# A change to a kernel

A Trainium2 kernel in raw Bass. Each change is traced through the code before it is run; then its result is given, and at the end why.

## The inputs

The reference program's inputs, by name, type and shape:

~~~text
L0_attn_x: float32 [32, 256, 128]
L0_attn_w_qkv: float32 [384, 128]
L0_attn_b_qkv: float32 [384]
L0_attn_w1_write: float32 [64, 128]
L0_attn_w2_write: float32 [64, 128]
L0_attn_w1_read: float32 [64, 128]
L0_attn_w2_read: float32 [64, 128]
L0_attn_w_out: float32 [128, 128]
L0_attn_b_out: float32 [128]
L0_attn_decay_logits: float32 [16]
L0_attn_bias_scale: float32 [16]
L0_ffn_Wg: float32 [128, 8]
L0_ffn_W1: float32 [8, 128, 256]
L0_ffn_W2: float32 [8, 128, 256]
L0_ffn_W3: float32 [8, 256, 128]
L0_c: float32 [32, 128]
L0_wmod: float32 [128, 768]
~~~

## The kernel

This version passes the check below. Parts that the changes do not touch are left out, as marked.

~~~python
import concourse.bass as bass
from concourse import mybir
from contextlib import ExitStack
fp32 = mybir.dt.float32
f32r = mybir.dt.float32r
bf16 = mybir.dt.bfloat16
i32 = mybir.dt.int32
u32 = mybir.dt.uint32
ALU = mybir.AluOpType
ACT = mybir.ActivationFunctionType
AX = mybir.AxisListType
P = 128
NB, T, D = 32, 256, 128
H, DH, PD = 16, 8, 4
NT = T // P
E, HF = 8, 256
NS, NM, NR = 6, 14, 6
COMP_K = ((0, 3, 0), (3, 2, 1), (5, 1, 2))
COMP_Q = ((0, 3, 0), (3, 2, 0), (5, 1, 0))
CAP = NB * T + P
ROW = D + 2
# ... lines 22 to 28 stand in the diff
SCALE = float(DH) ** -0.5
EPS = 1e-5
MASK = -1e30
class Signal:
    def __init__(self, sem, per):
        self.sem, self.per = sem, per
def wait(eng, signal, batch, k=None):
    value = batch * signal.per + (signal.per if k is None else k)
    if not isinstance(value, int) or value > 0:
        eng.wait_ge(signal.sem, value)
def settle(eng, settled):
    eng.sem_inc(settled, 1)
JOBS = [
# ... lines 42 to 51 left out
def span(start, count):
    return slice(start, start + count) if isinstance(start, int) else bass.ds(start, count)
# ... lines 54 to 77 left out
def build(nc, x, w_qkv, b_qkv, w1_write, w2_write, w1_read, w2_read, w_out, b_out,
          decay_logits, bias_scale, Wg, W1, W2, W3, c, wmod, out):
    with ExitStack() as whole:
        def sb(stack, name, shape, dt=fp32):
            return stack.enter_context(nc.sbuf_tensor(name, shape, dt))
        held = []
        def sem(name):
            held.append(nc.alloc_semaphore(name=name))
            return held[-1]
        def release(mark):
            with nc.Block() as block:
                @block.gpsimd
                def _(pool):
                    nc.clear_and_free_semaphores(held[mark:])
            del held[mark:]
        def signal(name, per=1):
            return Signal(sem(name), per)
        x_all = sb(whole, "x_all", [P, NB * NT * D])
        run = sb(whole, "run", [P, E], bf16)
# ... lines 97 to 110 stand in the diff
        w_outT = a("w_outT", [P, P])
        bias_kq = a("bias_kq", [P, 2])
        gate_bias = a("gate_bias", [P, NB])
# ... lines 114 to 116 left out
        decay = a("decay", [P, H, P])
        line_decay = a("line_decay", [6 * H, 2, P])
        line_scale = a("line_scale", [P, 2 * NT, H])
        iota8 = a("iota8", [P, E])
# ... lines 121 to 127 stand in the diff
        QI = [a(f"QI{n}", [P, H, T], bf16) for n in range(2)]
        VP = [a(f"VP{n}", [P, NT, H, 32]) for n in range(2)]
        mark = len(held)
        setup(nc, ExitStack(), sem, sb, locals())
        release(mark)
        attend(nc, whole, attention, sb, sem, signal, locals())
        attention.close()
        release(mark)
        experts(nc, whole, sb, sem, signal, locals())
def setup(nc, stack, sem, sb, v):
    x, mod, ident = v["x"], v["mod"], v["ident"]
    w_proj, decay = v["w_proj"], v["decay"]
    with stack:
# ... lines 141 to 158 left out
        tA = stack.enter_context(nc.psum_tensor("tA", [P, 512], fp32))
# ... lines 160 to 167 left out
        gates_ok, rows_ok, columns_ok, out_bias_ok = sem("gates_ok"), sem("rows_ok"), sem("columns_ok"), sem("out_bias_ok")
        xd = x.rearrange("b (t p) d -> p (b t) d", p=P)
        with nc.Block() as block:
            @block.sync
            def _(sp):
                sp.dma_start(wq_raw[:], v["w_qkv"].rearrange("(m p) d -> p m d", p=P)).then_inc(ld_w, 16)
                for n, w in enumerate(("w1_write", "w1_read", "w2_write", "w2_read")):
                    sp.dma_start(wl_raw[:, n, :], v[w]).then_inc(ld_w, 16)
                sp.dma_start(wo_raw[:], v["w_out"]).then_inc(ld_w, 16)
# ... lines 177 to 182 stand in the diff
                n = [0]
                def step(ins):
                    ins.then_inc(pool_step, 1)
                    n[0] += 1
                    pool.wait_ge(pool_step, n[0])
                step(nc.gpsimd.memset(ident[:], 0.0))
                nc.gpsimd.affine_select(out=ident[:], in_=ident[:], compare_op=ALU.not_equal, fill=1.0, base=0,
                                        pattern=[[-1, P]], channel_multiplier=1).then_inc(ident_ok, 1)
# ... lines 191 to 202 left out
                nc.gpsimd.iota(no_i[:], pattern=[[1, TILES]], base=0, channel_multiplier=0)
                nc.gpsimd.memset(tri0[:], 1.0)
                step(nc.gpsimd.iota(ec_i[:], pattern=[[CAP, E]], base=0, channel_multiplier=1))
                nc.gpsimd.tensor_copy(v["ebase"][:], eb_i[:])
                nc.gpsimd.tensor_copy(v["ecol"][:], ec_i[:])
                nc.gpsimd.tensor_copy(v["tile_no"][:], no_i[:])
                step(nc.gpsimd.affine_select(out=tri1[:], in_=tri0[:], compare_op=ALU.is_gt, fill=0.0, base=0,
# ... lines 210 to 217 stand in the diff
                nc.gpsimd.tensor_copy(v["causal"][:], mask1[:])
                nc.gpsimd.wait_ge(ident_ok, 1)
                step(nc.gpsimd.tensor_copy(v["identb"][:], ident[:]))
                step(nc.gpsimd.memset(zero_rows[:], 0.0))
                for par in range(2):
                    for kq, half in ((0, 1), (1, 0)):
                        main = v["kq_rows"][par][kq, 0:RAW0].rearrange("(s r) h t -> r h s t", s=NS)[DH:NM]
                        pool.dma_start(main.rearrange("r h s t -> (r h) s t")[:, :, half * P:half * P + P],
                                       zero_rows[0:6 * H].unsqueeze(1).broadcast_to([6 * H, NS, P])).then_inc(v["zeros_stored"], 16)
# ... lines 227 to 233 left out
                nc.gpsimd.affine_select(out=decay[:], in_=decay[:], compare_op=ALU.is_gt, fill=0.0, base=0,
                                        pattern=[[0, H], [1, P]], channel_multiplier=-1).then_inc(setup_done, 1)
                pool.wait_ge(setup_done, 1)
            @block.tensor
            def _(pe):
                pe.wait_ge(ident_ok, 1)
                pe.wait_ge(ld_c, 16 * 2)
                nc.tensor.transpose(tC[:, 256:256 + NB], c_raw[:], ident[0:NB, 0:NB]).then_inc(cT_ok, 1)
# ... lines 242 to 256 left out
                pe.wait_ge(silu_ok, 1)
                for m in range(6):
                    last = nc.tensor.matmul(tC[:, m * NB:(m + 1) * NB], wmod_sb[:, m * D:(m + 1) * D], silu_c[:],
# ... lines 260 to 268 stand in the diff
                act.dma_start(wmod_sb[:], v["wmod"]).then_inc(ld_c, 16)
                act.dma_start(logit[:], v["decay_logits"].rearrange("(a n) -> a n", a=1).broadcast_to([P, H])).then_inc(ld_d, 16)
                act.dma_start(bscale[:], v["bias_scale"].rearrange("(a n) -> a n", a=1).broadcast_to([P, H])).then_inc(ld_v, 16)
                act.dma_start(bias_qkv[:], v["b_qkv"].rearrange("(a n) -> a n", a=1).broadcast_to([P, 3 * D])).then_inc(ld_v, 16)
# ... lines 273 to 275 left out
                nc.scalar.activation(silu_c[:], tC[:, 256:256 + NB], ACT.Silu).then_inc(silu_ok, 1)
# ... lines 277 to 279 left out
                nc.scalar.activation(lz[:], ez[:], ACT.Ln, bias=1.0).then_inc(ln_ok, 1)
                act.wait_ge(arg_ok, 1)
                nc.scalar.activation(v["line_decay"][:], v["line_decay"][:], ACT.Exp, scale=line_log[:]).then_inc(act_step, 1)
# ... lines 283 to 292 stand in the diff
                def step(ins):
                    ins.then_inc(dve_step, 1)
                    n[0] += 1
                    dve.wait_ge(dve_step, n[0])
                for par in range(2):
                    nc.vector.memset(v["QF"][par][:].rearrange("p h t -> p (h t)").bitcast(u32), 0)
                dve.wait_ge(ld_d, 16)
                step(nc.vector.tensor_scalar(lam2[:], logit[:], -1.0, None, ALU.mult))
                nc.vector.tensor_tensor(az[:], logit[:], lam2[:], ALU.max).then_inc(az_ok, 1)
                nc.vector.memset(v["QI"][0][:].rearrange("p h t -> p (h t)").bitcast(u32), 0)
                dve.wait_ge(wT_ok, 1)
                by_dim = lambda t: t.rearrange("p (h d) -> p d h", d=DH)
                nc.vector.tensor_copy(w_proj[:, 0:P].rearrange("p (d h) -> p d h", d=DH), by_dim(tA[:, P:2 * P]))
                nc.vector.tensor_scalar(w_proj[:, P:2 * P].rearrange("p (d h) -> p d h", d=DH), by_dim(tA[:, 0:P]), SCALE, None, ALU.mult)
                nc.vector.tensor_copy(w_proj[:, 2 * P:3 * P], tA[:, 2 * P:3 * P])
# ... lines 308 to 319 left out
                nc.vector.tensor_copy(log_rep[:], ez[:].unsqueeze(1).broadcast_to([P, 6, H])).then_inc(az_ok, 1)
# ... lines 321 to 344 left out
def attend(nc, whole, stack, sb, sem, signal, v):
    x_all, mod, ident = v["x_all"], v["mod"], v["ident"]
    run, onesb, trib, xg, kq_rows = v["run"], v["onesb"], v["trib"], v["xg"], v["kq_rows"]
    w_proj, w_outT, bias_kq, decay = v["w_proj"], v["w_outT"], v["bias_kq"], v["decay"]
    causal, identb = v["causal"], v["identb"]
    KT2 = 2 * NT
    with stack.enter_context(ExitStack()):
        a = lambda name, shape, dt=fp32: sb(stack, name, shape, dt)
        KT, QF, QI, VP = v["KT"], v["QF"], v["QI"], v["VP"]
# ... lines 354 to 391 left out
        slot_f = a("slot_f", [P, NT, 2]); slot_i = a("slot_i", [P, NT, 2], i32)
        stage = [a(f"stage{n}", [P, NT, 2, ROW]) for n in range(2)]
        ps = lambda name, shape: stack.enter_context(nc.psum_tensor(name, shape, fp32))
        pre = ps("pre", [P, 2, 512])
        sc = ps("sc", [P, 2, 512])
# ... lines 397 to 402 stand in the diff
            sem(n) for n in ("sp_settled", "dve_settled", "pool_settled", "act_settled", "init"))
        stats, var, rstd, shift, normed = signal("stats", 2), signal("var"), signal("rstd"), signal("shift"), signal("normed")
        stats2, var2, rstd2, shift2, normed2 = (
            signal("stats2", 2), signal("var2"), signal("rstd2"), signal("shift2"), signal("normed2"))
        norm_step, norm_step2 = signal("norm_step", 2), signal("norm_step2", 2)
        outered, crossed, squares, sums, clamped = (signal(n) for n in ("outered", "crossed", "squares", "sums", "clamped"))
# ... lines 409 to 414 left out
        pre_ready, maxed = signal("pre_ready", 8), signal("maxed", 8)
# ... lines 416 to 418 left out
        inc_ready, weighed = signal("inc_ready", 8), signal("weighed", 8)
        sc_ready, added, exped, pv_ready = (signal(n, 8) for n in ("sc_ready", "added", "exped", "pv_ready"))
        head_out = signal("head_out", 2)
        recip = signal("recip", 2)
        route_step = signal("route_step", 8)
        gap_exp, probs, hot_added, slots_ready, run_added = (
# ... lines 425 to 430 stand in the diff
            .rearrange("p k (t x) -> p k t x", t=NT)[:, :, :, 0:triple].rearrange("p k t (r h) -> p k t r h", h=H)
        cross_last = flat[:, triple:13 * triple].rearrange("p (k x) -> p k x", k=2) \
            .rearrange("p k (t x) -> p k t x", t=NT)[:, :, :, 0:triple].rearrange("p k t (r h) -> p k t r h", h=H)
# ... lines 434 to 437 left out
        with nc.Block() as block:
            @block.sync
            def _(sp):
                def hold(signal, batch, k=None):
                    wait(sp, signal, batch, k)
# ... lines 443 to 449 left out
                def spread(dst, parts, kq, done):
                    for s0, count, part in COMP_K if kq == 0 else COMP_Q:
                        src = parts[:, part:part + 1].broadcast_to([parts.shape[0], count, parts.shape[2]]) if kq == 0 else parts[:, 0:count]
                        sp.dma_start(dst[:, s0:s0 + count], src).then_inc(done, 16)
# ... lines 454 to 463 left out
                def load_rows(jb, par, half):
# ... lines 465 to 470 left out
                    done = rows_loaded[half].sem
                    sp.dma_start(KT[par][0:TOP, heads, :], kq_rows[par][0, :, heads, :]).then_inc(done, 16)
                    sp.dma_start(QF[par][0:RAW0, heads, :], kq_rows[par][1, 0:RAW0, heads, :]).then_inc(done, 16)
                    sp.dma_start(QI[par][RAW0:TOP, heads, :], kq_rows[par][1, RAW0:TOP, heads, :]).then_inc(done, 16)
                def load_peaks(jb, par, half):
                    hold(used[f"max{half}"], jb)
                    sp.dma_start(QF[par][TOP:TOP + 3, 8 * half:8 * half + 8, :], peakT[half][:]).then_inc(peak_loaded[half].sem, 16)
# ... lines 478 to 489 left out
                        store_dims(b + 3, 1 - par)
                sp.wait_ge(v["mod_stored"], 16)
# ... lines 492 to 497 stand in the diff
                    wait(pe, weighed, b, p)
                    for n in range(2):
                        h = 2 * p + n
                        for t in range(NT):
                            blk = slice(t * P, (t + 1) * P)
                            last = nc.tensor.matmul(inc[:, n, t, :], KT[par][:, h, blk], QI[par][:, h, blk],
                                                    start=True, stop=True)
                    last.then_inc(inc_ready.sem, 1)
                def scores(b, par, p):
# ... lines 507 to 515 left out
                    last.then_inc(sc_ready.sem, 1)
                def prescores(b, par, p):
                    if p % 4 == 0:
                        wait(pe, rows_loaded[p // 4], b)
                    wait(pe, maxed, b, p)
# ... lines 521 to 526 left out
                    last.then_inc(pre_ready.sem, 1)
                def values_out(b, par, p):
# ... lines 529 to 533 left out
                    for n in range(2):
                        h = 2 * p + n
                        rows = slice(32 * (h % 4), 32 * (h % 4) + 32)
# ... lines 537 to 541 left out
                def job(n, b, par):
                    _, _, name, off, bk = JOBS[n]
# ... lines 544 to 641 left out
                def jobs(b, par, p, place):
                    for n, (slot, where, _, _, _) in enumerate(JOBS):
                        if (slot, where) == (p, place):
# ... lines 645 to 650 stand in the diff
                    for p in range(8):
                        if p == 0 and live(b) and not live(b - 1):
                            weigh(b, 0)
                        if live(b):
                            wait(dve, sc_ready, b, p + 1)
                            wait(dve, weighed, b, p + 1)
                            diag = sc[:, :, 0:512].rearrange("p n (t k) -> p n t k", t=2)[:, :, :, 0:P]
                            nc.vector.tensor_tensor(diag, diag, tt[p % 2][:], ALU.add).then_inc(added.sem, 1)
# ... lines 659 to 664 left out
                        if live(pb):
                            half, i = pp // 4, 2 * (pp % 4)
                            wait(dve, pre_ready, pb, pp + 1)
                            if pp % 4 == 0:
                                wait(dve, peak_step, pb - 1, 2 * half + 2)
                            nc.vector.reduce_max(peak[half][:, i:i + 2, 0:3],
                                                 pre[:, :, 0:3 * P].rearrange("p n (g k) -> p n g k", g=3), AX.X)\
                              .then_inc(maxed.sem, 1)
                            if pp % 4 == 3:
                                wait(dve, maxed, pb, 4 * half + 4)
                                nc.vector.reduce_max(peak[half][:, :, 3], peak[half][:, :, 1:3], AX.X).then_inc(peaked.sem, 1)
# ... lines 676 to 701 left out
                def extras(b, par, p):
# ... lines 703 to 736 left out
                    if p == 3 and live(b - 3):
                        jb, mine = b - 3, stage[1 - par]
# ... lines 739 to 772 left out
                    if p == 7 and live(b - 1):
# ... lines 774 to 776 left out
                        nc.vector.tensor_tensor(xs, bank[BANK["res"]][:, 0:T], xs, ALU.add).then_inc(used["res"].sem, 1)
# ... lines 778 to 780 left out
                        for t in range(NT):
                            nc.vector.bn_stats(st2[:, t, :], x_all[:, span(jb * T + t * D, D)]).then_inc(stats2.sem, 1)
# ... lines 783 to 788 left out
                def heads_norm(jb, half):
# ... lines 790 to 796 left out
                    nc.vector.tensor_tensor(
                        attn[:, :, 64 * half:64 * half + 64].rearrange("p t (q d) -> p t q d", d=DH), B[:, :, :, 0:DH],
                        rden[:].unsqueeze(3).broadcast_to([P, NT, 8, DH]), ALU.mult).then_inc(used[f"head{half}"].sem, 1)
                nc.vector.memset(three_halves[:], 1.5)
                for n in range(2):
# ... lines 802 to 807 stand in the diff
                    B = bank[BANK[name]]
                    wait(act, ready[name], jb)
                    done = used[name].sem
                    if name == "norm":
                        wait(act, ready["v"], jb - 2)
                        nc.scalar.activation(hT[par][:, 1:T + 1], B[:, 0:T], ACT.Identity, bias=mod[:, 0, one(jb)],
                                             scale=mod[:, 1, one(jb)]).then_inc(done, 1)
                    elif name == "kq":
# ... lines 816 to 819 left out
                        last.then_inc(done, 1)
                    elif name == "lineT":
                        wait(act, line_low, jb - 1)
                        nc.scalar.activation(line_val[:, 0:2 * T], B[0:6 * H, :], ACT.Copy).then_inc(done, 1)
                    elif name == "lines":
                        wait(act, outered, jb - 1)
                        nc.scalar.activation(lines[:], B[:, :].rearrange("p (t s i) -> p s t i", t=NT, s=4), ACT.Copy).then_inc(done, 1)
                    elif name == "v":
                        wait(act, pv_ready, jb - 2)
                        nc.scalar.activation(VP[par][:, :, :, 0:DH], B[:, 0:T].rearrange("p (t h d) -> p t h d", t=NT, d=DH),
                                             ACT.Copy).then_inc(done, 1)
                    elif name[:-1] == "max":
                        half = int(name[-1])
                        wait(act, peak_loaded[half], jb - 1)
                        nc.scalar.activation(peakT[half][:], B[0:24, 0:T], ACT.Copy, scale=-1.0).then_inc(done, 1)
                    elif name == "attnT":
                        nc.scalar.activation(attnT[:], B[:, 0:T], ACT.Copy).then_inc(done, 1)
                    elif name == "out":
                        wait(act, ready["res"], jb - 1)
                        nc.scalar.activation(yT[:], B[:, 0:T], ACT.Identity, bias=v["gate_bias"][:, one(jb)],
                                             scale=mod[:, 2, one(jb)]).then_inc(done, 1)
# ... lines 841 to 862 left out
                def body(b, par):
                    for p in range(8):
# ... lines 865 to 891 left out
                        if p == 3 and live(b + 3):
                            wait(act, used["kq"], b + 3)
                            wait(act, dims_stored, b + 2)
                            nc.scalar.activation(dim_part[:, 0], dim_val[:], ACT.Copy).then_inc(dim_high.sem, 1)
# ... lines 896 to 907 left out
                        if p == 6 and live(b + 3):
                            wait(act, dim_rested, b + 3)
                            nc.scalar.activation(dim_part[:, 1], dim_rest[:], ACT.Copy).then_inc(dim_mid.sem, 1)
                        if p == 7 and live(b + 4):
                            normalise(b + 4, shift, rs1, nb1, xhat, ready["norm"], normed)
                def normalise(jb, shift, rs, nb, xhat, read, done):
# ... lines 914 to 916 left out
                    for t in range(NT):
                        last = nc.scalar.activation(xhat[:, t, :], x_all[:, span(jb * T + t * D, D)], ACT.Identity,
                                                    bias=nb[:, t:t + 1], scale=rs[:, t:t + 1])
                    last.then_inc(done.sem, 1)
# ... lines 921 to 926 stand in the diff
                    for p in range(8):
                        if p == 0 and live(b + 2):
# ... lines 929 to 933 left out
                        if p == 1 and live(b + 2):
                            wait(pool, line_high, b + 2)
                            nc.gpsimd.tensor_tensor(line_rest[:], line_val[:], line_part[:, 0, :], ALU.subtract).then_inc(line_rested.sem, 1)
                        if p == 2 and live(b + 3):
                            crosses(b + 3)
                        if p == 3 and live(b + 2):
                            wait(pool, line_mid, b + 2)
                            nc.gpsimd.tensor_tensor(line_part[:, 2, :], line_rest[:], line_part[:, 1, :], ALU.subtract).then_inc(line_low.sem, 1)
# ... lines 942 to 946 left out
                        if p == 5 and live(b + 3):
                            wait(pool, dim_high, b + 3)
                            nc.gpsimd.tensor_tensor(dim_rest[:], dim_val[:], dim_part[:, 0], ALU.subtract).then_inc(dim_rested.sem, 1)
# ... lines 950 to 955 left out
                        if p == 7 and live(b + 3):
                            wait(pool, dim_mid, b + 3)
                            nc.gpsimd.tensor_tensor(dim_part[:, 2], dim_rest[:], dim_part[:, 1], ALU.subtract).then_inc(dim_low.sem, 1)
# ... lines 959 to 968 left out
                def split_peaks(jb, half):
                    wait(pool, peaked, jb, half + 1)
                    part = peak_part[half]
# ... lines 972 to 1024 left out
                def line_values(jb):
                    wait(pool, root_squared, jb)
                    a0, a1 = newton
                    nc.gpsimd.tensor_tensor(a1[:], a0[:], norm_half[:], ALU.mult).then_inc(newton_step.sem, 1)
# ... lines 1029 to 1032 left out
                    nc.gpsimd.tensor_tensor(a1[:], a0[:], root[:], ALU.mult).then_inc(newton_step.sem, 1)
                    wait(pool, newton_step, jb, 3)
                    nc.gpsimd.tensor_tensor(a0[:], a1[:], v["line_scale"][:], ALU.mult).then_inc(newton_step.sem, 1)
# ... lines 1036 to 1041 left out
                def decayed(jb):
                    wait(pool, used["lineT"], jb)
                    nc.gpsimd.tensor_tensor(
                        line_val[:, 2 * T:3 * T].rearrange("p (n k) -> p n k", n=2),
                        line_val[:, 0:2 * T].rearrange("p (n k) -> p n k", n=4)[:, 0:4:3, :],
                        v["line_decay"][:], ALU.mult).then_inc(line_decayed.sem, 1)
                pool.wait_ge(init, 1)
                iterations(pool, body)
# ... lines 1050 to 1077 stand in the diff
        silu = [a(f"silu{n}", [P, HF]) for n in range(2)]
        hid = [a(f"hid{n}", [P, HF]) for n in range(2)]
# ... lines 1080 to 1098 stand in the diff
        h_turned, h_kept = signal("h_turned", RING), signal("h_kept", RING)
        y_ready, y_scaled = signal("y_ready", RING), signal("y_scaled", RING)
# ... lines 1101 to 1107 stand in the diff
        def tiles(engine, body):
            body(0, RING)
            with engine.Fori(1, LAST) as i:
                body(i, RING)
            body(LAST, TILES % RING)
        def known(engine, table, count, most):
            _, values = nc.values_load_multi_w_load_instructions(
                table[0:1, count], engines=[engine], min_val=0, max_val=most,
                skip_runtime_bounds_check_because="the table is worked out from counts on the chip and bounded there")
            return values
        def quarter(c):
# ... lines 1119 to 1128 stand in the diff
            return not isinstance(i, int) or 0 <= i * RING + r < TILES
# ... lines 1130 to 1146 stand in the diff
                        if not (isinstance(i, int) and i == 0):
                            wait(sp, y_sent[r % 8], i - 1, 16 * (r // 8 + 1))
                        sp.dma_start(xt[r][:], xg[span(row, P), :]).then_inc(x_loaded[r].sem, 16)
                tiles(sp, body)
                for n in range(8):
                    sp.wait_ge(y_sent[n].sem, 16 * (TILES // 8))
                for o in range(8):
                    sp.dma_start(ya[o // 2][:, eighth(o)], yab_rows[0, :, o * QN // 2:(o + 1) * QN // 2]).then_inc(y_loaded[o], 16)
                for c in range(16):
                    q, n = quarter(c)
                    wait(sp, summed, c)
                    sp.dma_start(outd[:, 2 * c:2 * c + 2], ya[q][:, n].rearrange("p (b t) d -> p b t d", t=NT)).then_inc(stored, 16)
# ... lines 1159 to 1172 stand in the diff
                    nc.tensor.matmul(out, x_hi[r % 2][:], w_hi[:, span(e, 1), :].rearrange("p e h -> p (e h)"), start=True, stop=False)
                    nc.tensor.matmul(out, x_hi[r % 2][:], w_lo[:, span(e, 1), :].rearrange("p e h -> p (e h)"), start=False, stop=False)
                    nc.tensor.matmul(out, x_lo[r % 2][:], w_hi[:, span(e, 1), :].rearrange("p e h -> p (e h)"), start=False, stop=True)\
# ... lines 1176 to 1190 left out
                def body(i, count):
# ... lines 1192 to 1198 left out
                        if exists(i, r - 2):
                            down(i, r - 2, expert[r])
                    if isinstance(i, int) and i == LAST:
# ... lines 1202 to 1231 stand in the diff
                def body(i, count):
                    for r in range(count):
                        wait(act, up_ready, i, r + 1)
                        wait(act, hidden, i, r - 1)
                        nc.scalar.activation(silu[r % 2][:], up[r % 2][:, 0:HF], ACT.Silu).then_inc(silued.sem, 1)
# ... lines 1237 to 1240 left out
                def keep_h(i, r):
                    wait(act, h_turned, i, r + 1)
                    wait(act, y_ready, i, r - 1)
                    nc.scalar.activation(hidT[r % 2][:], hT[r % 2][:, 0:HF], ACT.Copy).then_inc(h_kept.sem, 1)
# ... lines 1245 to 1247 left out
                keep_h(LAST, TILES % RING - 1)
                for n in range(8):
                    act.wait_ge(y_sent[n].sem, 16 * (TILES // 8))
                for o in range(8):
# ... lines 1252 to 1289 stand in the diff
                                            ALU.subtract).then_inc(x_low.sem, 1)
                def scale_y(i, r):
                    wait(dve, y_ready, i, r + 1)
                    if r >= 8:
                        wait(dve, y_sent[r % 8], i, 16 * (r // 8))
                    elif not (isinstance(i, int) and i == 0):
                        wait(dve, y_sent[r % 8], i - 1, 2 * RING + 16 * (r // 8))
                    nc.vector.tensor_scalar(y_out[r % 8][:], y[r % 2][:, 0:D], xt[r % RING][:, D + 1:D + 2], None, ALU.mult)\
                      .then_inc(y_scaled.sem, 1)
                def body(i, count):
                    for r in range(count):
                        wait(dve, silued, i, r + 1)
                        wait(dve, h_turned, i, r - 1)
                        nc.vector.tensor_tensor(hid[r % 2][:], silu[r % 2][:], up[r % 2][:, HF:H2], ALU.mult).then_inc(hidden.sem, 1)
# ... lines 1304 to 1309 left out
                tiles(dve, body)
                scale_y(LAST, TILES % RING - 2)
                scale_y(LAST, TILES % RING - 1)
# ... lines 1313 to 1322 stand in the diff
                    wait(dve, gated, c)
                    nc.vector.tensor_tensor(ya[q][:, n], ya[q][:, n], x_all[:, c * 512:(c + 1) * 512].rearrange("p (n d) -> p n d", d=D),
                                            ALU.add).then_inc(summed.sem, 1)
# ... lines 1326 to 1331 left out
            def _(pool):
# ... lines 1333 to 1341 left out
def kernel(**inputs):
# ... lines 1343 to 1348 left out
    for name in _INS:
        arr = _np.ascontiguousarray(inputs[name])
        arrays[f"in_{name}"] = arr
        args.append(nc.dram_tensor(f"in_{name}", arr.shape, _mybir.dt.from_np(arr.dtype), kind="ExternalInput").ap())
# ... lines 1353 to 1355 left out
~~~

## The check

Each version is built for the chip and then run in the instruction-level simulator with its race detector on. The run must end, and the outputs must be finite and agree with the reference within bounds. A version can fail by a data race, a semaphore race, a deadlock, NaN or inf, wrong values, a read of memory that it has not written, or a refusal by the build. The simulator fills memory that was never written with NaN and refuses most reads of bytes that still belong to an earlier tile. The race detector takes semaphore waits and drains, with what follows from them, as order. Queue order serves between TensorE's matmuls and transposes, except in the row-tile case below; on another engine it does not order a compute instruction's write after an earlier compute instruction's read, whatever the distance. It also counts as data races, when nothing orders them, two engines on one PSUM bank and 32-partition quadrant, reads included; two matmuls from different row tiles of one tiling mode into one bank and quadrant; and two Pool instructions in which different Q7 cores both read or both write the same 16 partitions, the cores being counted from each operand's start partition. A wait on an engine's compute instruction covers its earlier compute instructions. Most reads of SBUF or PSUM bytes last written under another tensor's name are refused, padding included.

## Change 1, to the kernel above

~~~diff
--- before.py
+++ after.py
@@ -22,7 +22,7 @@
 TILES = 136
 RING = 16
 XROWS = E * CAP + 8 * P
-YROWS = 2 * NB * T + 16 * P
+YROWS = 2 * NB * T + P
 NV = NM + NR
 RAW0 = NS * NM
 TOP = NS * NV
@@ -97,14 +97,19 @@
         onesb = sb(whole, "onesb", [P, P], bf16)
         ecol = sb(whole, "ecol", [P, E])
         tile_no = sb(whole, "tile_no", [1, TILES])
-        pads = sb(whole, "pads", [P, 16, ROW])
+        pads = sb(whole, "pads", [16, 8, ROW])
+        w_hi = sb(whole, "w_hi", [P, E, 2 * HF], f32r)
+        w_lo = sb(whole, "w_lo", [P, E, 2 * HF], f32r)
+        w3 = sb(whole, "w3", [P, E, 2, D])
+        expert_i = sb(whole, "expert_i", [1, TILES + RING], i32)
+        row_i = sb(whole, "row_i", [1, TILES], i32)
         xg = nc.dram_tensor("xg", (XROWS, ROW), fp32).ap()
         yab = nc.dram_tensor("yab", (YROWS, D), fp32).ap()
         kq_rows = [nc.dram_tensor(f"kq_rows{n}", (2, TOP, H, T), bf16).ap() for n in range(2)]
-        mod_rows = nc.dram_tensor("mod_rows", (NB, 3 * D), fp32).ap()
+        mod_rows = nc.dram_tensor("mod_rows", (NB, D), fp32).ap()
         mod = sb(whole, "mod", [P, 6, NB])
         ident = sb(whole, "ident", [P, P])
-        mod_stored, zeros_stored = sem("mod_stored"), sem("zeros_stored")
+        mod_stored, zeros_stored, w_loaded = sem("mod_stored"), sem("zeros_stored"), sem("w_loaded")
         attention = whole.enter_context(ExitStack())
         a = lambda name, shape, dt=fp32: sb(attention, name, shape, dt)
         w_proj = a("w_proj", [P, 640])
@@ -121,7 +126,7 @@
         ebase = a("ebase", [P, E])
         trib = a("trib", [P, P], bf16)
         ids = a("ids", [P, NB, NT, 2], i32)
-        modr = a("modr", [NB, 3, D])
+        modr = a("modr", [NB, D])
         neg_half = a("neg_half", [P, NT])
         KT = [a(f"KT{n}", [P, H, T], bf16) for n in range(2)]
         QF = [a(f"QF{n}", [P, H, T], bf16) for n in range(2)]
@@ -177,6 +182,10 @@
                 for n in range(8):
                     k = NB * NT // 8
                     sp.dma_start(v["x_all"][:, n * k * D:(n + 1) * k * D].rearrange("p (n d) -> p n d", d=D), xd[:, n * k:(n + 1) * k, :]).then_inc(ld_x, 16)
+                w_raw = v["w_lo"][:].bitcast(fp32).rearrange("p e (n h) -> p e n h", n=2)
+                for n, w in enumerate(("W1", "W2")):
+                    sp.dma_start(w_raw[:, :, n, :], v[w].rearrange("e p h -> p e h")).then_inc(v["w_loaded"], 16)
+                sp.dma_start(v["w3"][:], v["W3"].rearrange("e (m p) d -> p e m d", p=P)).then_inc(v["w_loaded"], 16)
                 sp.wait_ge(ld_x, 128)
             @block.gpsimd
             def _(pool):
@@ -210,8 +219,8 @@
                                              pattern=[[1, P]], channel_multiplier=-1))
                 nc.gpsimd.tensor_copy(v["trib"][:], tri1[:])
                 step(nc.gpsimd.memset(v["pads"][:], 0.0))
-                step(nc.gpsimd.iota(v["pads"][:, :, D:D + 1].bitcast(i32), pattern=[[P, 16], [0, 1]], base=2 * NB * T,
-                                    channel_multiplier=1))
+                step(nc.gpsimd.iota(v["pads"][:, :, D:D + 1].bitcast(i32), pattern=[[1, 8], [0, 1]], base=2 * NB * T,
+                                    channel_multiplier=8))
                 step(nc.gpsimd.memset(mask0[:], 0.0))
                 step(nc.gpsimd.affine_select(out=mask1[:], in_=mask0[:], compare_op=ALU.is_ge, fill=MASK, base=0,
                                              pattern=[[-1, P]], channel_multiplier=1))
@@ -260,9 +269,7 @@
                                             start=True, stop=True)
                 last.then_inc(mod_ok, 1)
                 pe.wait_ge(gates_ok, 1)
-                for n, m in enumerate((3, 4, 5)):
-                    last = nc.tensor.transpose(tA[0:NB, n * D:(n + 1) * D], mod[:, m, :], ident[:])
-                last.then_inc(rows_ok, 1)
+                nc.tensor.transpose(tA[0:NB, 0:D], mod[:, 5, :], ident[:]).then_inc(rows_ok, 1)
             @block.scalar
             def _(act):
                 act.dma_start(c_raw[:], v["c"]).then_inc(ld_c, 16)
@@ -283,10 +290,10 @@
                 nc.scalar.activation(decay[:], decay[:], ACT.Exp).then_inc(exp_ok, 1)
                 act.wait_ge(ld_v, 64)
                 act.wait_ge(rows_ok, 1)
-                nc.scalar.activation(v["modr"][:].rearrange("b m d -> b (m d)"), tA[0:NB, 0:3 * D], ACT.Copy)\
+                nc.scalar.activation(v["modr"][:], tA[0:NB, 0:D], ACT.Copy)\
                   .then_inc(act_step, 1)
                 act.wait_ge(act_step, 3)
-                act.dma_start(v["mod_rows"], v["modr"][:].rearrange("b m d -> b (m d)")).then_inc(v["mod_stored"], 16)
+                act.dma_start(v["mod_rows"], v["modr"][:]).then_inc(v["mod_stored"], 16)
             @block.vector
             def _(dve):
                 n = [0]
@@ -397,6 +404,16 @@
         inc = ps("inc", [P, 2, NT, P])
         pv = ps("pv", [P, 2, T])
         bank = [ps(f"bank{n}", [P, 512]) for n in range(2)]
+        count_i = a("count_i", [1, E], i32)
+        tiles_i = a("tiles_i", [1, E], i32)
+        cum = [a(f"cum{n}", [1, E + 4]) for n in range(4)]
+        pad_at = a("pad_at", [P, E], i32)
+        by_tile = lambda tile: tile[0:1].rearrange("p h t -> p (h t)")[:, 0:TILES * E].rearrange("p (n e) -> p n e", e=E)
+        is_past = by_tile(decay)
+        past_tiles = by_tile(QI[0][:].rearrange("p h t -> p (h t)").bitcast(fp32).rearrange("p (h t) -> p h t", h=H))
+        spent = QI[1][0:1].rearrange("p h t -> p (h t)").bitcast(fp32)
+        expert_f, before_f, tile_base, row_f = (spent[:, n * TILES:(n + 1) * TILES] for n in range(4))
+        w_hi, w_lo, expert_i, row_i, pads = v["w_hi"], v["w_lo"], v["expert_i"], v["row_i"], v["pads"]
         ready = {j: signal("ready_" + j) for _, _, j, _, _ in JOBS}
         used = {j: signal("used_" + j) for _, _, j, _, _ in JOBS}
         sp_settled, dve_settled, pool_settled, act_settled, init = (
@@ -425,6 +442,8 @@
             signal(n) for n in ("gap_exp", "probs", "hot_added", "slots_ready", "run_added"))
         numbered, run_half = signal("numbered"), signal("run_half")
         scattered = signal("scattered", 64)
+        counted, table_step, pads_known, padded, w_high = (
+            sem(n) for n in ("counted", "table_step", "pads_known", "padded", "w_high"))
         flat = cross[:].rearrange("p k x -> p (k x)")
         triple = 3 * H
         cross_first = flat[:, 0:16 * triple].rearrange("p (k x) -> p k x", k=2)[:, :, 0:6 * triple] \
@@ -492,6 +511,15 @@
                 sp.wait_ge(v["zeros_stored"], 16 * 4)
                 sp.wait_ge(init, 1)
                 iterations(sp, body)
+                sp.dma_start(xg[E * CAP:XROWS, :].rearrange("(n p r) d -> p n (r d)", p=16, r=8),
+                             pads[:].rearrange("p r d -> p (r d)").unsqueeze(1).broadcast_to([16, 8, 8 * ROW])).then_inc(padded, 16)
+                sp.wait_ge(pads_known, 1)
+                _, rows = nc.values_load_multi_w_load_instructions(
+                    pad_at[0:1, :], engines=[mybir.EngineType.SP], min_val=0, max_val=E * CAP - P,
+                    skip_runtime_bounds_check_because="the rows are worked out from counts on the chip and bounded there")
+                for row in rows:
+                    sp.dma_start(xg[span(row, P), :].rearrange("(p r) d -> p r d", p=16), pads[:]).then_inc(padded, 16)
+                sp.wait_ge(padded, 16 * (E + 1))
             @block.tensor
             def _(pe):
                 def incidences(b, par, p):
@@ -645,6 +673,9 @@
                             job(n, b, par)
                 pe.wait_ge(init, 1)
                 iterations(pe, body)
+                wait(pe, run_added, NB - 1)
+                wait(pe, maxed, NB - 1)
+                nc.tensor.matmul(pre[:, 0, 0:E], onesb[:], run[:], start=True, stop=True).then_inc(counted, 1)
             @block.vector
             def _(dve):
                 def body(b, par):
@@ -802,6 +833,37 @@
                     last = nc.vector.memset(hT[n][:, 0:1], 0.0)
                 last.then_inc(init, 1)
                 iterations(dve, body)
+                n = [0]
+                def step(ins):
+                    ins.then_inc(table_step, 1)
+                    n[0] += 1
+                    dve.wait_ge(table_step, n[0])
+                for k in range(3):
+                    nc.vector.memset(cum[k][:], 0.0)
+                nc.vector.memset(cum[3][:], 0.0)
+                step(nc.vector.memset(expert_i[:], 0))
+                dve.wait_ge(counted, 1)
+                nc.vector.tensor_tensor(pad_at[:], pre[:, 0, 0:E], v["ecol"][:], ALU.add).then_inc(pads_known, 1)
+                step(nc.vector.tensor_scalar(count_i[:], pre[0:1, 0, 0:E], float(P - 1), None, ALU.add))
+                step(nc.vector.tensor_scalar(tiles_i[:], count_i[:], 7, None, ALU.logical_shift_right))
+                step(nc.vector.tensor_copy(cum[0][:, 4:], tiles_i[:]))
+                for k, by in enumerate((1, 2, 4)):
+                    step(nc.vector.tensor_tensor(cum[k + 1][:, 4:], cum[k][:, 4:], cum[k][:, 4 - by:E + 4 - by], ALU.add))
+                each = [1, TILES, E]
+                step(nc.vector.tensor_tensor(is_past, v["tile_no"][:].unsqueeze(2).broadcast_to(each),
+                                             cum[3][:, 4:].unsqueeze(1).broadcast_to(each), ALU.is_ge))
+                nc.vector.reduce_sum(expert_f, is_past, AX.X)
+                step(nc.vector.tensor_tensor(past_tiles, is_past, cum[0][:, 4:].unsqueeze(1).broadcast_to(each), ALU.mult))
+                nc.vector.tensor_scalar(expert_i[:, 2:TILES + 2], expert_f, float(E - 1), None, ALU.min)
+                step(nc.vector.reduce_sum(before_f, past_tiles, AX.X))
+                step(nc.vector.scalar_tensor_tensor(out=tile_base, in0=before_f, scalar=-1.0, in1=v["tile_no"][:],
+                                                    op0=ALU.mult, op1=ALU.add))
+                step(nc.vector.tensor_scalar(row_f, expert_f, float(CAP), None, ALU.mult))
+                nc.vector.scalar_tensor_tensor(out=row_i[:], in0=tile_base, scalar=float(P), in1=row_f,
+                                               op0=ALU.mult, op1=ALU.add)
+                for e in range(E):
+                    dve.wait_ge(w_high, e + 1)
+                    nc.vector.tensor_tensor(w_lo[:, e, :], w_lo[:, e, :].bitcast(fp32), w_hi[:, e, :].bitcast(fp32), ALU.subtract)
             @block.scalar
             def _(act):
                 def evacuate(name, jb, par):
@@ -921,6 +983,9 @@
                 act.wait_ge(init, 1)
                 nc.scalar.preload_act_table_set("natural_log_exp_and_others")
                 iterations(act, body)
+                act.wait_ge(v["w_loaded"], 16 * 3)
+                for e in range(E):
+                    nc.scalar.activation(w_hi[:, e, :], w_lo[:, e, :].bitcast(fp32), ACT.Copy).then_inc(w_high, 1)
             @block.gpsimd
             def _(pool):
                 def body(b, par):
@@ -1050,28 +1115,12 @@
                 wait(pool, scattered, NB - 1)
 def experts(nc, whole, sb, sem, signal, v):
     H2 = 2 * HF
-    x_all, run, onesb, pads, xg, yab = v["x_all"], v["run"], v["onesb"], v["pads"], v["xg"], v["yab"]
-    ident = v["ident"]
+    x_all, xg, yab = v["x_all"], v["xg"], v["yab"]
+    ident, w_hi, w_lo, w3, expert_i, row_i = v["ident"], v["w_hi"], v["w_lo"], v["w3"], v["expert_i"], v["row_i"]
     QN = NB * NT // 4
     with whole.enter_context(ExitStack()) as stack:
         a = lambda name, shape, dt=fp32: sb(stack, name, shape, dt)
-        w_raw = a("w_raw", [P, E, 2, HF])
-        w_hi = a("w_hi", [P, E, H2], f32r)
-        w_lo = a("w_lo", [P, E, H2], f32r)
-        w3 = a("w3", [P, E, 2, D])
         gate_row = a("gate_row", [P, NB, D])
-        count_i = a("count_i", [1, E], i32)
-        tiles_i = a("tiles_i", [1, E], i32)
-        cum = [a(f"cum{n}", [1, E + 4]) for n in range(4)]
-        is_past = a("is_past", [1, TILES, E])
-        past_tiles = a("past_tiles", [1, TILES, E])
-        expert_f = a("expert_f", [1, TILES])
-        before_f = a("before_f", [1, TILES])
-        tile_base = a("tile_base", [1, TILES])
-        row_f = a("row_f", [1, TILES])
-        expert_i = a("expert_i", [1, TILES + RING], i32)
-        row_i = a("row_i", [1, TILES], i32)
-        pad_at = a("pad_at", [P, E], i32)
         xt = [a(f"xt{n}", [P, ROW]) for n in range(RING)]
         x_hi = [a(f"x_hi{n}", [P, P], f32r) for n in range(2)]
         x_lo = [a(f"x_lo{n}", [P, P], f32r) for n in range(2)]
@@ -1080,19 +1129,13 @@
         hidT = [a(f"hidT{n}", [P, HF]) for n in range(2)]
         y_out = [a(f"y_out{n}", [P, D]) for n in range(8)]
         ya = [a(f"ya{n}", [P, QN, D]) for n in range(4)]
-        yb = [a(f"yb{n}", [P, QN, D]) for n in range(3)]
-        yb.append(w_raw[:].rearrange("p e n h -> p (e n h)")[:, 0:QN * D].rearrange("p (n d) -> p n d", d=D))
+        yb = [a(f"yb{n}", [P, QN, D]) for n in range(4)]
         ps = lambda name, shape: stack.enter_context(nc.psum_tensor(name, shape, fp32))
         up = [ps(f"up{n}", [P, H2]) for n in range(2)]
         xT = [ps(f"xT{n}", [P, 512]) for n in range(2)]
         hT = [ps(f"hidT_ps{n}", [P, 512]) for n in range(2)]
         y = [ps(f"y{n}", [P, 512]) for n in range(2)]
-        w_loaded = [sem(f"w_loaded{n}") for n in range(4)]
-        w3_loaded, gates_loaded, spare_padded = (sem(n) for n in ("w3_loaded", "gates_loaded", "spare_padded"))
-        padded = [sem(f"padded{n}") for n in range(3)]
-        w_high, w_low = sem("w_high"), sem("w_low")
-        sending, counted, table_step, pads_known, tables_known = (
-            sem(n) for n in ("sending", "counted", "table_step", "pads_known", "tables_known"))
+        gates_loaded, sending = sem("gates_loaded"), sem("sending")
         x_loaded = [signal(f"x_loaded{n}", 16) for n in range(RING)]
         x_turned, x_high, x_low = signal("x_turned", RING), signal("x_high", RING), signal("x_low", RING)
         up_ready, silued, hidden = signal("up_ready", RING), signal("silued", RING), signal("hidden", RING)
@@ -1101,7 +1144,8 @@
         y_sent = [signal(f"y_sent{n}", 2 * RING) for n in range(8)]
         y_loaded = [sem(f"y_loaded{n}") for n in range(8)]
         sums = up + xT
-        paired, gated, summed, stored = signal("paired"), signal("gated"), signal("summed"), sem("stored")
+        on_pe = [c for c in range(16) if c % 4 != 3]
+        paired, added, gated, summed, stored = signal("paired"), signal("added_up"), signal("gated"), signal("summed"), sem("stored")
         LAST = TILES // RING
         yab_rows = yab[0:2 * NB * T, :].rearrange("(k p n) d -> k p n d", k=2, p=P)
         outd = v["out"].rearrange("b (t p) d -> p b t d", p=P)
@@ -1119,10 +1163,6 @@
             return c // 4, slice(4 * (c % 4), 4 * (c % 4) + 4)
         def eighth(o):
             return slice(o % 2 * QN // 2, (o % 2 + 1) * QN // 2)
-        def pad(dma, engine, group, done):
-            rows = known(engine, pad_at, slice(group[0], group[-1] + 1), E * CAP - P)
-            for e, row in zip(group, rows):
-                dma(xg[span(row, P), :], pads[:, e, :]).then_inc(done, 16)
         def tile_at(i, r):
             return i * RING + r
         def exists(i, r):
@@ -1130,17 +1170,6 @@
         with nc.Block() as block:
             @block.sync
             def _(sp):
-                for e in range(E):
-                    for n, w in enumerate(("W1", "W2")):
-                        sp.dma_start(w_raw[:, e, n, :], v[w][e]).then_inc(w_loaded[e // 2], 16)
-                sp.dma_start(gate_row[:].rearrange("p b d -> p (b d)"),
-                             v["mod_rows"][:, 2 * D:3 * D].unsqueeze(0).broadcast_to([P, NB, D])).then_inc(gates_loaded, 16)
-                sp.wait_ge(pads_known, 1)
-                pad(sp.dma_start, mybir.EngineType.SP, range(0, 4), padded[0])
-                sp.wait_ge(padded[0], 16 * 4)
-                sp.wait_ge(padded[1], 16 * 4)
-                sp.wait_ge(spare_padded, 16)
-                sp.wait_ge(tables_known, 2)
                 def body(i, count):
                     rows = known(mybir.EngineType.SP, row_i, span(tile_at(i, 0), count), XROWS - P)
                     for r, row in enumerate(rows):
@@ -1159,14 +1188,11 @@
                 sp.wait_ge(stored, 16 * 16)
             @block.tensor
             def _(pe):
-                nc.tensor.matmul(y[0][:, 0:E], onesb[:], run[:], start=True, stop=True).then_inc(counted, 1)
                 def turn_x(i, r):
                     wait(pe, x_loaded[r % RING], i + r // RING)
                     wait(pe, x_low, i, r - 1)
                     nc.tensor.transpose(xT[r % 2][:, 0:P], xt[r % RING][:, 0:D], ident[:]).then_inc(x_turned.sem, 1)
                 def upward(i, r, e):
-                    if isinstance(i, int) and i == 0 and r == 0:
-                        pe.wait_ge(w_low, E)
                     wait(pe, x_low, i, r + 1)
                     wait(pe, hidden, i, r - 1)
                     out = up[r % 2][:]
@@ -1202,30 +1228,22 @@
                         turn_h(i, count - 1)
                         down(i, count - 2, expert[count])
                         down(i, count - 1, expert[count + 1])
-                pe.wait_ge(tables_known, 1)
-                pe.wait_ge(w3_loaded, 16)
                 turn_x(0, 0)
                 turn_x(0, 1)
                 tiles(pe, body)
-                for c in range(16):
+                for m, c in enumerate(on_pe):
                     q, n = quarter(c)
-                    if c % 2 == 0:
-                        pe.wait_ge(y_loaded[c // 2], 32)
-                    if c >= 4:
-                        wait(pe, gated, c - 4)
+                    pe.wait_ge(y_loaded[c // 2], 32)
+                    if m >= 4:
+                        wait(pe, gated, on_pe[m - 4])
                     for k, part in enumerate((ya, yb)):
-                        last = nc.tensor.matmul(sums[c % 4][:], ident[:], part[q][:, n].rearrange("p n d -> p (n d)"),
+                        last = nc.tensor.matmul(sums[m % 4][:], ident[:], part[q][:, n].rearrange("p n d -> p (n d)"),
                                                 start=(k == 0), stop=(k == 1))
                     last.then_inc(paired.sem, 1)
             @block.scalar
             def _(act):
-                act.dma_start(w3[:], v["W3"].rearrange("e (m p) d -> p e m d", p=P)).then_inc(w3_loaded, 16)
-                act.dma_start(xg[E * CAP:XROWS, :].rearrange("(n p) d -> p n d", p=P), pads[:, 8:16, :]).then_inc(spare_padded, 16)
-                act.wait_ge(pads_known, 1)
-                pad(act.dma_start, mybir.EngineType.Activation, range(4, 8), padded[1])
-                for e in range(E):
-                    act.wait_ge(w_loaded[e // 2], 64)
-                    nc.scalar.activation(w_hi[:, e, :], w_raw[:, e].rearrange("p n h -> p (n h)"), ACT.Copy).then_inc(w_high, 1)
+                act.dma_start(gate_row[:].rearrange("p b d -> p (b d)"),
+                              v["mod_rows"].unsqueeze(0).broadcast_to([P, NB, D])).then_inc(gates_loaded, 16)
                 def x_first(i, r):
                     wait(act, x_turned, i, r + 1)
                     nc.scalar.activation(x_hi[r % 2][:], xT[r % 2][:, 0:P], ACT.Copy).then_inc(x_high.sem, 1)
@@ -1252,38 +1270,6 @@
                     act.dma_start(yb[o // 2][:, eighth(o)], yab_rows[1, :, o * QN // 2:(o + 1) * QN // 2]).then_inc(y_loaded[o], 16)
             @block.vector
             def _(dve):
-                n = [0]
-                def step(ins):
-                    ins.then_inc(table_step, 1)
-                    n[0] += 1
-                    dve.wait_ge(table_step, n[0])
-                for k in range(3):
-                    nc.vector.memset(cum[k][:], 0.0)
-                nc.vector.memset(cum[3][:], 0.0)
-                step(nc.vector.memset(expert_i[:], 0))
-                dve.wait_ge(counted, 1)
-                nc.vector.tensor_tensor(pad_at[:], y[0][:, 0:E], v["ecol"][:], ALU.add).then_inc(pads_known, 1)
-                step(nc.vector.tensor_scalar(count_i[:], y[0][0:1, 0:E], float(P - 1), None, ALU.add))
-                step(nc.vector.tensor_scalar(tiles_i[:], count_i[:], 7, None, ALU.logical_shift_right))
-                step(nc.vector.tensor_copy(cum[0][:, 4:], tiles_i[:]))
-                for k, by in enumerate((1, 2, 4)):
-                    step(nc.vector.tensor_tensor(cum[k + 1][:, 4:], cum[k][:, 4:], cum[k][:, 4 - by:E + 4 - by], ALU.add))
-                each = [1, TILES, E]
-                step(nc.vector.tensor_tensor(is_past[:], v["tile_no"][:].unsqueeze(2).broadcast_to(each),
-                                             cum[3][:, 4:].unsqueeze(1).broadcast_to(each), ALU.is_ge))
-                nc.vector.reduce_sum(expert_f[:], is_past[:], AX.X)
-                step(nc.vector.tensor_tensor(past_tiles[:], is_past[:], cum[0][:, 4:].unsqueeze(1).broadcast_to(each), ALU.mult))
-                nc.vector.tensor_scalar(expert_i[:, 2:TILES + 2], expert_f[:], float(E - 1), None, ALU.min).then_inc(tables_known, 1)
-                step(nc.vector.reduce_sum(before_f[:], past_tiles[:], AX.X))
-                step(nc.vector.scalar_tensor_tensor(out=tile_base[:], in0=before_f[:], scalar=-1.0, in1=v["tile_no"][:],
-                                                    op0=ALU.mult, op1=ALU.add))
-                step(nc.vector.tensor_scalar(row_f[:], expert_f[:], float(CAP), None, ALU.mult))
-                nc.vector.scalar_tensor_tensor(out=row_i[:], in0=tile_base[:], scalar=float(P), in1=row_f[:],
-                                               op0=ALU.mult, op1=ALU.add).then_inc(tables_known, 1)
-                for e in range(E):
-                    dve.wait_ge(w_high, e + 1)
-                    nc.vector.tensor_tensor(w_lo[:, e, :], w_raw[:, e].rearrange("p n h -> p (n h)"),
-                                            w_hi[:, e, :].bitcast(fp32), ALU.subtract).then_inc(w_low, 1)
                 def x_rest(i, r):
                     wait(dve, x_high, i, r + 1)
                     nc.vector.tensor_tensor(x_lo[r % 2][:], xT[r % 2][:, 0:P], x_hi[r % 2][:].bitcast(fp32),
@@ -1313,10 +1299,16 @@
                 dve.wait_ge(gates_loaded, 16)
                 def gate(c):
                     q, n = quarter(c)
-                    wait(dve, paired, c)
-                    nc.vector.tensor_tensor(ya[q][:, n].rearrange("p (b t) d -> p b t d", t=NT),
-                                            sums[c % 4][:].rearrange("p (b t d) -> p b t d", t=NT, d=D),
-                                            gate_row[:, 2 * c:2 * c + 2].unsqueeze(2).broadcast_to([P, 2, NT, D]),
+                    mine = ya[q][:, n].rearrange("p (b t) d -> p b t d", t=NT)
+                    if c in on_pe:
+                        wait(dve, paired, on_pe.index(c))
+                        total = sums[on_pe.index(c) % 4][:].rearrange("p (b t d) -> p b t d", t=NT, d=D)
+                    else:
+                        dve.wait_ge(y_loaded[c // 2], 32)
+                        nc.vector.tensor_tensor(ya[q][:, n], ya[q][:, n], yb[q][:, n], ALU.add).then_inc(added.sem, 1)
+                        wait(dve, added, c // 4)
+                        total = mine
+                    nc.vector.tensor_tensor(mine, total, gate_row[:, 2 * c:2 * c + 2].unsqueeze(2).broadcast_to([P, 2, NT, D]),
                                             ALU.mult).then_inc(gated.sem, 1)
                 def add_x(c):
                     q, n = quarter(c)
~~~

### Trace

1. The hunks, in order:
- `YROWS` loses 15·P rows.
- `pads` becomes [16, 8, ROW]. `w_hi`, `w_lo`, `w3`, `expert_i`, `row_i` move to the outer stack. `mod_rows` and `modr` shrink to D columns. `w_loaded` is new, allocated before `mark`.
- Setup SP loads W1 and W2 into `w_lo`, and W3 into `w3`.
- The `pads` iota becomes 8p+r. PE transposes only `mod[:, 5, :]`, and ACT copies and stores that.
- `attend` gains the small tables, aliases into `decay`, `QI[0]` and `QI[1]`, and five semaphores. SP pads `xg`, PE counts into `pre`, DVE builds the tables and `w_lo`, ACT builds `w_hi`.
- `experts` loses that work; `yb[3]` gets its own tensor; every fourth output chunk is summed on DVE.

2. Pad shapes. The iota gives 2·NB·T + 8p + r, so 16384..16511, inside `YROWS` = 16512. The spare DMA covers 1024 rows as n=8, p=16, r=8. Its source is [16, 8, 1040], with (r d) contiguous at 8·130 = 1040. Row n·128+8p+r receives slot (p, r), so the 128 indices inside one tile are distinct. The dynamic DMA writes [16, 8, 130] from the same shape. There are nine DMAs of 16, and `sp.wait_ge(padded, 16 * (E + 1))` asks for 144, which is exact.

3. Do several tiles now scatter into the same dump rows? Formerly 16 groups had separate rows; now all share 128. There are 136 tiles. The real ones number at most 135, because eight remainders waste at most 8·127 = 1016 rows. So at least one spare tile exists, and it is normally next to a partial tile or another spare, both naming row 16384. The values are zeros scaled by a zero in column D+1, and output reads stop at `yab[0:2 * NB * T, :]`, so values cannot suffer.

4. Are those scatters ordered? `y_sent[r % 8]` separates tiles eight apart, not neighbours. The Trainium skill (DMA) states that two DMAs through the same engine or queue are not ordered; only a completion wait orders them. The scatter itself and any use of `sending` lie in the left-out Pool lines 1333 to 1341, so neither its waits nor its form can be read. This stays open as the main risk.

5. Weight loads. `w_raw[:, :, n, :]` is [P, E, 256] and W1 rearranged is the same. Three DMAs bring `w_loaded` to 48. The semaphore precedes `mark`, so `release(mark)` leaves it alone. ACT waits `16 * 3` before reading. ACT writes `w_hi[:, e, :]`; DVE waits `w_high` e+1, then writes `w_lo[:, e, :]` in place, element for element. ACT's read of that slice ended with the increment, and DVE's view of the DMA follows through ACT's wait. The bitcast keeps the tensor's name.

6. The counting matmul. `wait(pe, run_added, NB - 1)` is 32 and `wait(pe, maxed, NB - 1)` is 31·8+8 = 256, the last `reduce_max` of `pre`. The write lands in bank 0 of `pre` with that reader finished. DVE waits `counted` before reading. `pad_at` row 0 is count + e·CAP, since `ecol` on partition 0 is e·CAP; SP waits `pads_known`.

7. Aliased tables. 136·8 = 1088 floats fit in 2048, in `decay` and in `QI[0]` seen as fp32. Four slices of 136 fit in `QI[1]`. Could PE still be reading QI? `counted` comes from PE's last matmul and covers all its earlier ones. SP's loads touch `QI[par][RAW0:TOP]`, partitions 84..119, never partition 0. Earlier DVE reads of `decay` are covered by the `step` waits that precede `is_past`. Readers of `decay` in left-out lines cannot be checked.

8. Table chain. `reduce_sum(expert_f, is_past, AX.X)` has no increment, but the step on `past_tiles` comes later on DVE and its wait covers it. `tile_base` and `row_f` are stepped before `row_i`. For a first spare tile expert_f = 8 and the row is 8·CAP, the padded spare area.

9. Removed waits in `experts`: `tables_known`, `w_low`, `w3_loaded`, `padded`, `spare_padded`. The W3 load now sits in setup's block, their other producers in the previous block. SP waits `padded` and ACT waits `w_loaded` inside it, so the DMAs are complete there. The last `w_lo` and `row_i` writes carry no increment and rely on the block boundary plus `release`. That boundary must already order engines: `release` clears all those semaphores from Pool with no wait of its own.

10. Modulation rows. One transpose of `mod[:, 5, :]` feeds `tA[0:NB, 0:D]`, and ACT waits `rows_ok` 1. The `act_step` count of 3 is unaffected. The old reader took columns 2D:3D, which was m=5, so `gate_row` receives the same data. SP waited `mod_stored` in `attend`.

11. Output sums. `on_pe` has 12 entries. At m=0, c=0 no wait is needed; at m=4, c=5 the wait is `gated` for c=0, value 1, and `sums[0]` is free; at m=11, c=14 it waits for `on_pe[7]` = 9, value 10. DVE waits `paired` by index, so c=14 asks for 12. For c=3, 7, 11, 15 it waits `y_loaded[c // 2]` 32, adds, then waits `added` at 1..4 before the in-place multiply. PE never reads those chunks. No cycle forms, because PE waits only on earlier gates.

12. Space. Attention gains 16384+16384+8192 bytes for weights, plus small tables, and loses 4160 from `pads`. The total cannot be formed, as many tensors are left out. In `experts` the growth is small: `yb[3]` is 8 KiB while the 16 KiB `w_raw` goes.

13. Weighing. Every printed chain closes. The riskiest access is the shared dump rows of step 3, whose ordering lies in unseen lines; if the scatters are unordered and tracked by row, a data race comes first. Next is the unsignalled `w_lo` handoff, closed by the block boundary before `release`. With the deciding scatter lines absent, the forecast is a narrow pass.

Verdict before the run: it passes the check (chance of passing: 57 in 100).

### Result

The version failed with a data race.

~~~text
RaceCondition: Single-core race (core 0)
WRITE(yab) without proper synchronization with prior op WRITE(yab) that updates y_sent2 to 272, but this WRITE only waited on y_sent2 >= 256 since its last clear or decrement (32 increments before that are not counted). Both are SDMA packets (numbered per (queue, engine) ring, over the whole run, in the order their producers registered them): prior is packet #262 on SWDGE queue 0 (qPoolDynamic) engine 12; current is packet #263 on SWDGE queue 0 (qPoolDynamic) engine 0: different SDMA engines of one queue, and nothing but a waited semaphore orders packets across engines. Remedy: wait the earlie [cut]
Prior Instruction I-10899 :  PL DMACopy out=[dt.float32@yab_set:[[128, 16512], [1, 128]]] in=[dt.float32@y_out2_set:[[128, 128], [1, 128]], dt.int32@xt2_set+128:[[130, 128], [1, 1]], R[Pool_last_index_10897]] queue=qPoolDynamic mode=Copy oob_is_err=True cce_op=AluOpType.bypass single_packet=False ant_dge_precooked=False  update:S[y_sent2]+=16
Current Instruction I-10904 :  PL DMACopy out=[dt.float32@yab_set:[[128, 16512], [1, 128]]] in=[dt.float32@y_out3_set:[[128, 128], [1, 128]], dt.int32@xt3_set+128:[[130, 128], [1, 1]], R[Pool_last_index_10902]] queue=qPoolDynamic mode=Copy oob_is_err=True cce_op=AluOpType.bypass single_packet=False ant_dge_precooked=False  update:S[y_sent3]+=16
~~~

## Trying a fix

Steps 3 and 4 found it: I-10899 (y_out2, y_sent2 to 272) and I-10904 (y_out3, waited y_sent2 >= 256) write yab's shared dump rows. The remedy is cut. Distinct rows are needed; a 128-byte index tail supplies them without restoring pads. Scatter lines are left out.

~~~diff
--- before.py
+++ after.py
@@ -23,5 +23,5 @@
 RING = 16
 XROWS = E * CAP + 8 * P
-YROWS = 2 * NB * T + P
+YROWS = 2 * NB * T + 16 * P
 NV = NM + NR
 RAW0 = NS * NM
@@ -99,4 +99,5 @@
         tile_no = sb(whole, "tile_no", [1, TILES])
         pads = sb(whole, "pads", [16, 8, ROW])
+        pad_tail = sb(whole, "pad_tail", [P, 16, 2])
         w_hi = sb(whole, "w_hi", [P, E, 2 * HF], f32r)
         w_lo = sb(whole, "w_lo", [P, E, 2 * HF], f32r)
@@ -219,7 +220,8 @@
                                              pattern=[[1, P]], channel_multiplier=-1))
                 nc.gpsimd.tensor_copy(v["trib"][:], tri1[:])
+                nc.gpsimd.memset(v["pad_tail"][:], 0.0)
                 step(nc.gpsimd.memset(v["pads"][:], 0.0))
-                step(nc.gpsimd.iota(v["pads"][:, :, D:D + 1].bitcast(i32), pattern=[[1, 8], [0, 1]], base=2 * NB * T,
-                                    channel_multiplier=8))
+                step(nc.gpsimd.iota(v["pad_tail"][:, :, 0:1].bitcast(i32), pattern=[[P, 16], [0, 1]], base=2 * NB * T,
+                                    channel_multiplier=1))
                 step(nc.gpsimd.memset(mask0[:], 0.0))
                 step(nc.gpsimd.affine_select(out=mask1[:], in_=mask0[:], compare_op=ALU.is_ge, fill=MASK, base=0,
@@ -521,4 +523,9 @@
                     sp.dma_start(xg[span(row, P), :].rearrange("(p r) d -> p r d", p=16), pads[:]).then_inc(padded, 16)
                 sp.wait_ge(padded, 16 * (E + 1))
+                for e, row in enumerate(rows):
+                    sp.dma_start(xg[span(row, P), D:ROW], v["pad_tail"][:, e, :]).then_inc(padded, 16)
+                sp.dma_start(xg[E * CAP:XROWS, D:ROW].rearrange("(n p) d -> p n d", p=P),
+                             v["pad_tail"][:, E:2 * E, :]).then_inc(padded, 16)
+                sp.wait_ge(padded, 32 * (E + 1))
             @block.tensor
             def _(pe):
~~~

Each expert's remainder and each of the eight spare tiles gets its own 128 dump rows. The tail DMAs start only after padded reaches 144, so they follow the full-row writes, and the last wait is 288. The new risks are 128 bytes of SBUF, eight-byte runs, and row registers kept for a second loop. A fault in the output sums, which the run had not reached, could still show. A pass is likely. Chance of passing: 82 in 100.

The patched version was refused by the build.

~~~text
AssertionError: ran out of SBUF while allocating tensor cum3 (dt.float32[1, 12]); need 48B, have 16B (base=229328, top=229344)
  line 139, in build: attend(nc, whole, attention, sb, sem, signal, locals())
  line 411, in attend: cum = [a(f"cum{n}", [1, E + 4]) for n in range(4)]
  line 361, in <lambda>: a = lambda name, shape, dt=fp32: sb(stack, name, shape, dt)
  line 82, in sb: return stack.enter_context(nc.sbuf_tensor(name, shape, dt))
~~~

### A second try, on top of the first

The first patch fell short: the build refused it before any race could be looked for, so its ordering is untested. Allocation of cum3 needs 48 bytes and finds 16 (229344 - 229328); pad_at, declared after it, needs E·4 = 32 more. The patch added pad_tail, 16·2·4 = 128 bytes, on the outer stack. Without it cum3 would have found 144 bytes, enough for both. So more than 64 bytes must be given back. Since the tail now carries the dump indices, `pads` holds only zeros, yet still takes 8·130·4 = 4160 bytes. One zero row per partition, [P, ROW], takes 520 bytes and serves every group: directly for an expert's 128 rows, and broadcast over eight groups for the spare area. That frees about 3,600 bytes and shrinks `pads` further, as the change intended.

~~~diff
--- before.py
+++ after.py
@@ -98,5 +98,5 @@
         ecol = sb(whole, "ecol", [P, E])
         tile_no = sb(whole, "tile_no", [1, TILES])
-        pads = sb(whole, "pads", [16, 8, ROW])
+        pads = sb(whole, "pads", [P, ROW])
         pad_tail = sb(whole, "pad_tail", [P, 16, 2])
         w_hi = sb(whole, "w_hi", [P, E, 2 * HF], f32r)
@@ -514,6 +514,6 @@
                 sp.wait_ge(init, 1)
                 iterations(sp, body)
-                sp.dma_start(xg[E * CAP:XROWS, :].rearrange("(n p r) d -> p n (r d)", p=16, r=8),
-                             pads[:].rearrange("p r d -> p (r d)").unsqueeze(1).broadcast_to([16, 8, 8 * ROW])).then_inc(padded, 16)
+                sp.dma_start(xg[E * CAP:XROWS, :].rearrange("(n p) d -> p n d", p=P),
+                             pads[:].unsqueeze(1).broadcast_to([P, 8, ROW])).then_inc(padded, 16)
                 sp.wait_ge(pads_known, 1)
                 _, rows = nc.values_load_multi_w_load_instructions(
@@ -521,5 +521,5 @@
                     skip_runtime_bounds_check_because="the rows are worked out from counts on the chip and bounded there")
                 for row in rows:
-                    sp.dma_start(xg[span(row, P), :].rearrange("(p r) d -> p r d", p=16), pads[:]).then_inc(padded, 16)
+                    sp.dma_start(xg[span(row, P), :], pads[:]).then_inc(padded, 16)
                 sp.wait_ge(padded, 16 * (E + 1))
                 for e, row in enumerate(rows):
~~~

Outer storage falls by about 3,600 bytes, far more than what is missing, so cum3 and pad_at fit. The zero rows cover the same 1024 spare rows and 128 rows per expert, and the tails still follow at padded 144, giving every group its own dump rows. Left over as risks are the eight-byte tail runs, the row registers kept for the second loop, and a hidden fault in the output sums. A pass is likely. Chance of passing: 83 in 100.

The patched version passed the check.

The pass confirms that separate dump rows remove the race and that the tensors now fit. The patched version was not run on a chip. It cures the fault by making the rows disjoint, with no added wait between scatters. The first try says that distinct rows are needed; by the rule, a completion wait between scatters that share rows would order them too, but no run tried that. It gives up the smaller `YROWS`, adds nine tail DMAs and writes columns `D:ROW` of the padding twice, hence the wait at 144. No run tested the tail without the smaller `pads`.

## Why change 1 failed

The rule, in the message and the Trainium skill's DMA page, is that only a waited semaphore orders such writes. Before the change, `YROWS = 2 * NB * T + 16 * P` and `pattern=[[P, 16], [0, 1]]` kept the groups' rows disjoint, so none was needed. The refused build adds that outer tensors count against `attend`'s space. On a chip (not run) both writers store zeros in the shared rows, and the result loads stop at `yab[0:2 * NB * T, :]`, so by the code only the checker objects.

The trace in hindsight. Step 3 found the shared rows and step 4 the missing order, but step 4 then left the matter open on the scatter's own lines and step 13 forecast "a narrow pass". That forecast leaned on some unseen wait that would serialise neighbouring scatters. The printed design speaks against that: eight `y_out` buffers with eight separate `y_sent` semaphores, and `scale_y` waiting only for the same slot, point to scatters kept in flight together. Step 3's remark that values cannot suffer is sound, but the check also fails on a write-write race, so it could not support a pass. Step 12 rightly left the space total open: the first patch met that limit, and the patched version passed once `pads` was cut to one zero row per partition. Its remark that in `experts` "the growth is small" is false: the 16 KiB `w_raw` goes and only the 8 KiB of `yb[3]` comes, while `w_hi`, `w_lo` and `w3` merely move to the outer stack, so that phase shrinks.

To carry over. When a change shrinks a dump area so that scatters which used disjoint rows now share them, check that each pair that can name the same row has a completion wait between its two scatters, or keep their rows separate. The race detector asks for this even if every value written is zero and never read.
